# A change to a kernel

A Trainium2 kernel in raw Bass. Each change is traced through the code before it is run; then its result is given, and at the end why.

## The inputs

From the reference program:

~~~python
kernel_name = 'mk_xattn_ffn_d1_seqx_r4_4d04ca'
~~~

The reference program's inputs, by name, type and shape:

~~~text
x: float32 [8, 512, 256]
ctx_1024: float32 [8, 512, 256]
L0_xattn_wq_w: float32 [256, 256]
L0_xattn_wq_b: float32 [256]
L0_xattn_wk_w: float32 [256, 256]
L0_xattn_wk_b: float32 [256]
L0_xattn_wv_w: float32 [256, 256]
L0_xattn_wv_b: float32 [256]
L0_xattn_wo_w: float32 [256, 256]
L0_xattn_wo_b: float32 [256]
L0_ffn_router_w: float32 [8, 256]
L0_ffn_w1: float32 [8, 256, 1024]
L0_ffn_w2: float32 [8, 1024, 256]
~~~

## The kernel

This version passes the check below. Parts that the changes do not touch are left out, as marked.

~~~python
from contextlib import ExitStack
import concourse.bass as bass
from concourse import mybir
F32 = mybir.dt.float32
F16 = mybir.dt.float16
BF16 = mybir.dt.bfloat16
I32 = mybir.dt.int32
U32 = mybir.dt.uint32
ALU = mybir.AluOpType
ACT = mybir.ActivationFunctionType
AX = mybir.AxisListType
P = 128
B, T, D = 8, 512, 256
NH, DH = 16, 16
KC = D // P
TT = T // P
E, HID = 8, 1024
HC = HID // P
N = B * T
REGION = N + P
XW = D
W_CW, W_ID, ROWW = XW, XW + E, XW + E + 1
WSC = 256.0
PARTS = 3
RUNS = ((0, 48, 0, 3), (48, 32, 0, 2), (80, 16, 0, 1))
# ... lines 26 to 38 stand in the diff
    rows_d = nc.dram_tensor("rows_d", [E * REGION, ROWW], F32).ap()
    with ExitStack() as ctx:
        def sb(name, shape, dt=F32):
            return ctx.enter_context(nc.sbuf_tensor(name, shape, dt))
# ... lines 43 to 47 left out
        ident16 = sb("ident16", [P, P], F16)
        tri = sb("tri", [P, P], BF16)
        ones = sb("ones", [P, P], BF16)
        iota_e = sb("iota_e", [P, TT, E])
        region = sb("region", [P, TT, E])
        tok_id = sb("tok_id", [P, B * TT], I32)
        pad_row = sb("pad_row", [P, ROWW])
        wq = sb("wq", [P, KC, D])
# ... lines 56 to 59 left out
        bqk = sb("bqk", [P, 4])
        bvb = sb("bvb", [P, D])
        bob = sb("bob", [P, D])
        xt = sb("xt", [P, TT, D])
        xr = sb("xr", [P, TT, D])
        ct = sb("ct", [P, KC, T])
        xn = sb("xn", [P, TT, D])
# ... lines 67 to 70 left out
        kst = sb("kst", [P, 4, 4, T], BF16)
        vn = sb("vn", [P, TT, D])
        vaug = sb("vaug", [P, 4, TT, 4, 32])
# ... lines 74 to 77 left out
        x1 = sb("x1", [P, TT, D])
        xn2 = sb("xn2", [P, TT, D])
# ... lines 80 to 90 left out
        eps_t = sb("eps_t", [P, 1])
# ... lines 92 to 96 left out
        base = sb("base", [P, 2, E])
        slots = sb("slots", [P, 2 * TT])
        slots_u = sb("slots_u", [P, 2 * TT], U32)
        cnt_i = sb("cnt_i", [P, 4, E], I32)
        cnt_f = sb("cnt_f", [P, 3, E])
        tab = sb("tab_tiles", [P, 2, E + 1], I32)
        wst = sb("wst", [P, 4 * HID])
        wsh = sb("wsh", [P, 8 * HID], F16)
        whl = [sb(f"whl{q}", [P, 8 * HID], F16) for q in range(2)]
        hf = xt[:].rearrange("p a b -> p (a b)")
# ... lines 107 to 113 stand in the diff
        meta_id = sb("meta_id", [P, 1], U32)
        iota_t = sb("iota_t", [P, TN])
        tt_f = wst[:, 0:2 * TN * (E - 1)].rearrange("p (a t e) -> p a t e", a=2, e=E - 1)
        tt_s = wst[:, 2 * HID:2 * HID + 7 * TN].rearrange("p (a t) -> p a t", a=7)
        tile_tab = sb("tile_tab", [P, 2, TN], I32)
        ys = pvs[:, 0:D]
        A = ps("A", [P, 2, T])
# ... lines 121 to 130 stand in the diff
        qk_in = [sem(f"s_qk{g}") for g in range(4)]
        mrow = [sem(f"s_mrow{g}") for g in range(4)]
        wld = [sem(f"s_wld{q}") for q in range(2)]
        def wait(eng, s, value):
            eng.wait_ge(s, value)
            if not isinstance(value, int):
                eng.sem_inc(S["passed"], 1)
        A4 = M[1][:].rearrange("p (q j r) -> p q j r", q=TT, j=4)
        XT16 = M[1][:].bitcast(F16)[:, 0:4 * P]
# ... lines 140 to 143 left out
        def _(sp):
            def load_w(w, src, sem_):
                sp.dma_start(w[:], src.rearrange("(c p) n -> p c n", p=P)).then_inc(sem_, 16)
            def load_x(b):
                sp.dma_start(xt[:], x[bass.ds(b, 1)].rearrange("a (t p) d -> p (a t) d", p=P)).then_inc(S["x_in"], 16)
            def load_ct(b):
                sp.dma_start(ct[:], ctxT[bass.ds(b, 1)].rearrange("a (c p) t -> p (a c) t", p=P)).then_inc(S["ct_in"], 16)
            def store_parts(n, i):
                dst, h = scr[i // 2], i % 2
                for c in range(PARTS):
                    wait(sp, (S["p1"], S["p2"], S["p3"])[c], 4 * n + ORDER.index(i) + 1)
                    at = c if i < 2 else PARTS - 1 - c
                    sp.dma_start(dst[bass.ds(n, 1), 8 * h:8 * h + 8, at].rearrange("a h d t -> (a h) d t"),
                                 parts[:, i, c, :]).then_inc(st_part[i], 16)
            def load_stack(n, g, first):
# ... lines 159 to 162 left out
                for st, src, runs in ((qst, scr[0], RUNS), (kst, scr[1], KRUNS)):
                    for r0, nr, c0, c1 in runs:
                        sp.dma_start(st[r0:r0 + nr, g],
                                     src[bass.ds(n, 1), 4 * g:4 * g + 4, c0:c1].rearrange("a h c d t -> (c d) (a h) t")
                                     ).then_inc(qk_in[g], 16)
            def store_x1(t):
                wait(sp, S["x1_s"], 2 * t + 2)
                sp.dma_start(out[bass.ds(t * T, T)].rearrange("(t p) d -> p t d", p=P), x1[:]).then_inc(S["x1_st"], 16)
            def load_xr(t, first):
                if not first:
                    wait(sp, S["x1_s"], 2 * t)
                sp.dma_start(xr[:], x[bass.ds(t, 1)].rearrange("a (t p) d -> p (a t) d", p=P)).then_inc(S["xr_in"], 16)
            def prep(e, first):
                if not first:
                    wait(sp, S["w_l"], 2 * e)
                sp.dma_start(wst[:, 0:2 * HID].rearrange("p (c n) -> p c n", c=KC),
                             w1[bass.ds(e, 1)].rearrange("a (c p) n -> p (a c) n", p=P)).then_inc(S["w_in"], 16)
                sp.dma_start(wst[:, 2 * HID:4 * HID].rearrange("p (c n) -> p c n", c=HC),
                             w2[bass.ds(e, 1)].rearrange("a (c p) n -> p (a c) n", p=P)).then_inc(S["w_in"], 16)
            def prep_out(e):
                wait(sp, S["w_l"], 2 * e + 2)
# ... lines 184 to 193 stand in the diff
            load_w(wo, woT, S["cin"])
            load_w(rw, rwT, S["cin"])
            for i in ORDER[:3]:
                store_parts(0, i)
            load_stack(0, 0, True)
            store_parts(0, ORDER[3])
            wait(sp, S["xn_s"], TT)
            load_x(1)
# ... lines 202 to 205 left out
            def batch(b, first, last):
                n, t = b + 1, b - 1
                if not first:
                    load_xr(t, first=(isinstance(b, int) and b == 1))
                    load_stack(b, 3, False)
                prep(b, first)
                if not last:
                    for i in ORDER[:2]:
                        store_parts(n, i)
                    wait(sp, S["xn_s"], TT * (n + 1))
# ... lines 216 to 220 left out
                if not last:
                    store_parts(n, ORDER[2])
                    load_stack(n, 0, False)
                    store_parts(n, ORDER[3])
# ... lines 225 to 227 left out
                    load_ct((b + 2) % B)
# ... lines 229 to 231 left out
            with sp.Fori(2, B - 1) as b:
                batch(b, False, False)
            batch(B - 1, False, True)
            store_x1(B - 1)
            wait(sp, S["tabs"], 1)
# ... lines 237 to 250 stand in the diff
                e = sp.value_load(tile_tab[0:1, 1, bass.ds(i, 1)], min_val=0, max_val=E - 1)
                wait(sp, S["y_s"], 2 * i + 2)
                sp.dma_start(meta_cw[:], rows_d[bass.ds(at, P), bass.ds(e + W_CW, 1)],
# ... lines 254 to 266 stand in the diff
            def once(instr, k):
                instr.then_inc(S["ponce"], 1)
                wait(pool, S["ponce"], k)
            once(nc.gpsimd.memset(ident[:], 0.0), 1)
# ... lines 271 to 295 stand in the diff
                wait(pool, S["r_s"], k)
                if not first:
                    wait(pool, st_part[i], 48 * n)
                nc.gpsimd.tensor_copy(parts[:, i, 1, :], rest[:, i % 2, :]).then_inc(S["p2"], 1)
                wait(pool, S["p2"], k)
                nc.gpsimd.tensor_tensor(parts[:, i, 2, :], rest[:, i % 2, :], parts[:, i, 1, :],
                                        ALU.subtract).then_inc(S["p3"], 1)
            def values(n, g, first):
                wait(pool, S["v_sb"], 2 * n + 2)
                if not first:
                    wait(pool, S["pv"], 16 * (n - 1) + 4 * (g + 1))
                c = slice(4 * DH * g, 4 * DH * g + 4 * DH)
                nc.gpsimd.tensor_tensor(vaug[:, g, :, :, 0:DH], vn[:, :, c].rearrange("p t (h d) -> p t h d", h=4),
                                        bvb[:, c].rearrange("p (a h d) -> p a h d", a=1, h=4)
                                        .to_broadcast([P, TT, 4, DH]), ALU.add).then_inc(S["vaug_s"], 1)
            def expert_low(e, k):
                wait(pool, S["w_h"], 16 * e + 8 * k + 8)
                a, hi, lo = wst[:, 2 * HID * k:2 * HID * k + 2 * HID], 4 * HID * k, 4 * HID * k + 2 * HID
                nc.gpsimd.tensor_tensor(wsh[:, lo:lo + 2 * HID], a, wsh[:, hi:hi + 2 * HID],
                                        ALU.subtract).then_inc(S["w_l"], 1)
            def residual(t):
                wait(pool, S["xr_in"], 16 * (t + 1))
                nc.gpsimd.tensor_tensor(xr[:], xr[:], bob[:].rearrange("p (a d) -> p a d", a=1).to_broadcast([P, TT, D]),
                                        ALU.add).then_inc(S["xb"], 1)
            def rows(t, first):
                wait(pool, S["xn2_s"], TT * (t + 1))
                if not first:
                    wait(pool, S["sct"], 128 * t)
                nc.gpsimd.tensor_copy(row16[:, :, 0:D], xn2[:]).then_inc(S["xh"], 1)
                wait(pool, S["xh"], t + 1)
                nc.gpsimd.tensor_tensor(row16[:, :, D:2 * D], xn2[:], row16[:, :, 0:D], ALU.subtract).then_inc(S["xl"], 1)
                nc.gpsimd.tensor_copy(row[:, :, W_ID].bitcast(I32), tok_id[:, bass.ds(t * TT, TT)]).then_inc(S["idw"], 1)
            def scatter(t):
                wait(pool, S["slot"], t + 1)
                wait(pool, S["cw_s"], t + 1)
                wait(pool, S["xl"], t + 1)
                wait(pool, S["idw"], t + 1)
                for c in range(2):
                    for tt in range(TT):
                        pool.indirect_dma_start(
                            rows_d, bass.IndirectOffsetOnAxis(slots_u[:, c * TT + tt:c * TT + tt + 1], axis=0),
# ... lines 337 to 342 stand in the diff
                n, t = b + 1, b - 1
                if not first:
                    values(b, 3, False)
                    residual(t)
                if not last:
                    for i in ORDER:
                        split(n, i, False)
                if not first:
                    wait(pool, S["wprep"], 16 * b)
                expert_low(b, 0)
                if not first:
                    rows(t, first=(isinstance(b, int) and b == 1))
# ... lines 355 to 373 left out
            wait(pool, S["wprep"], 16 * E)
            wait(pool, S["tabs"], 1)
            wait(pool, S["x1_st"], 16 * B)
            def expert(e, q, first, last=False):
                lo = pool.value_load(tab[0:1, 0, bass.ds(e, 1)], min_val=0, max_val=MAXT - 1)
                hi = pool.value_load(tab[0:1, 0, bass.ds(e + 1, 1)], min_val=1, max_val=MAXT)
                if not first and not last:
                    wait(pool, S["s2"], lo)
                    load_weights(e + 1, 1 - q)
                with pool.Fori(lo, hi) as i:
                    wait(pool, S["y_s"], 2 * i + 4)
# ... lines 385 to 391 left out
            expert(E - 2, 0, False)
            expert(E - 1, 1, False, True)
        @block.scalar
# ... lines 395 to 403 stand in the diff
                nc.scalar.activation(lnv[:, k], mv[:, k, :, 1], ACT.Ln, bias=eps_t[:, 0:1]).then_inc(ls, 1)
                act.wait_ge(ls, n + 1)
                nc.scalar.activation(nt[:, k, 0], lnv[:, k], ACT.Exp, scale=-0.5).then_inc(ys_, 1)
            def xnT_copy(n, c, first):
                act.wait_ge(S["xnT_ps"], 2 * n + c + 1)
                if not first and c == 0:
                    act.wait_ge(S["qk_ps"], 4 * n)
                copy(xnT[:, c], M[1][:]).then_inc(S["xnT_sb"], 1)
            def part1(n, i, first, m=2):
                order = ORDER.index(i)
                act.wait_ge(S["qk_ps"], 4 * n + order + 1)
                if not first:
                    act.wait_ge(st_part[i], 48 * n)
                nc.scalar.activation(parts[:, i, 0, :], M[m][:], ACT.Identity, bias=bqk[:, i:i + 1]).then_inc(S["p1"], 1)
            def v_copy(n, h, first, m=2):
                act.wait_ge(S["v_ps"], 2 * n + h + 1)
                if not first and h == 0:
                    act.wait_ge(S["vaug_s"], 4 * n)
                copy(vn[:, 2 * h:2 * h + 2], rows_of(m)).then_inc(S["v_sb"], 1)
            def pv_copy(G, first=False):
# ... lines 424 to 426 left out
                copy(pvs[:], PV[:]).then_inc(S["pve"], 1)
            def attnT_copy(t, c, first):
# ... lines 429 to 431 left out
                copy(attnT[:, c], M[1][:]).then_inc(S["attnT_sb"], 1)
            def xn2T_copy(t, c, first):
# ... lines 434 to 436 left out
                copy(xn2T[:, c], M[1][:]).then_inc(S["xn2T_sb"], 1)
            def lgT_copy(t, first):
                act.wait_ge(S["lgT_ps"], t + 1)
                if not first:
                    act.wait_ge(S["lg_ps"], t)
                copy(lgT[:], M[2][0:E, :]).then_inc(S["lgT_sb"], 1)
# ... lines 443 to 447 left out
            def max_rows(G, g):
                act.wait_ge(S["neg"], 2 * G + 2)
                for c in range(2):
                    act.dma_start(qst[KS + c:KS + c + 1, g].rearrange("a h t -> a (h t)"),
                                  mneg[:, c, :]).then_inc(mrow[g], 16)
            def expert_high(e, c, first):
                if c == 0:
                    act.wait_ge(S["w_in"], 32 * (e + 1))
                    if not first:
                        act.wait_ge(S["wprep"], 16 * e)
                at = T * c + (2 * HID if c >= 4 else 0)
                a = wst[:, T * c:T * c + T]
                nc.scalar.activation(a, a, ACT.Copy, scale=WSC).then_inc(S["w_h"], 1)
                act.wait_ge(S["w_h"], 16 * e + 2 * c + 1)
                copy(wsh[:, at:at + T], a).then_inc(S["w_h"], 1)
            def batch(b, first, last):
# ... lines 464 to 479 stand in the diff
                    if s == 3 and not first:
                        attnT_copy(t, 1, second)
                    if s % 4 == 2 and not (last and s == 14):
# ... lines 483 to 494 stand in the diff
                    for j in range(4):
                        k = (16 * b + s) * 4 + j
                        act.wait_ge(S["b_done"], k + 1)
# ... lines 498 to 504 left out
                    end(s)
            rstd(0, 0)
            part1(0, 2, True, 2)
# ... lines 508 to 513 stand in the diff
            v_copy(0, 1, True, 0)
            max_rows(0, 0)
            batch(0, True, False)
            batch(1, False, False)
            with act.Fori(2, B - 1) as b:
                batch(b, False, False)
            batch(B - 1, False, True)
            t = B - 1
            pv_copy(4 * B - 1)
            attnT_copy(t, 0, False)
            attnT_copy(t, 1, False)
            rstd(t, 1)
            xn2T_copy(t, 0, False)
            xn2T_copy(t, 1, False)
# ... lines 528 to 542 stand in the diff
            def stats_of(src, n, k, tt, wait):
                if wait is not None:
                    dve.wait_ge(*wait)
                v.bn_stats(stats[:, k, tt], src[:, tt]).then_inc(S[("bn", "bn2")[k]], 1)
            def aggregate(n, k):
                for tt in range(TT):
                    wait(dve, S[("bn", "bn2")[k]], TT * n + tt + 1)
                    v.bn_aggr(mv[:, k, tt], stats[:, k, tt]).then_inc(S[("ag", "ag2")[k]], 1)
            def newton(n, k, step):
                y, a, b_, c_, r = (nt[:, k, m] for m in range(5))
                nw = S[("nw", "nw2")[k]]
                if step == 0:
                    dve.wait_ge(S[("y0", "y02")[k]], n + 1)
                    v.tensor_tensor(a, y, y, ALU.mult).then_inc(nw, 1)
                    return
                dve.wait_ge(nw, 4 * n + step)
                if step == 1:
                    v.scalar_tensor_tensor(b_, mv[:, k, :, 1], EPS, a, ALU.add, ALU.mult).then_inc(nw, 1)
                if step == 2:
# ... lines 562 to 572 stand in the diff
                order = ORDER.index(i)
                dve.wait_ge(S["p1"], 4 * n + order + 1)
                if not (first and order < 2):
                    dve.wait_ge(S["p3"], 4 * n + order - 1)
                v.scalar_tensor_tensor(rest[:, i % 2, :], M[m][:], bqk[:, i:i + 1], parts[:, i, 0, :],
                                       ALU.add, ALU.subtract).then_inc(S["r_s"], 1)
# ... lines 579 to 582 left out
            def negate(G):
                dve.wait_ge(S["maxT"], G + 1)
                v.tensor_scalar(mneg[:, 0, :], M[0][0:16, 0:P], -1.0, None, ALU.mult).then_inc(S["neg"], 1)
                dve.wait_ge(S["neg"], 2 * G + 1)
                v.scalar_tensor_tensor(mneg[:, 1, :], M[0][0:16, 0:P], -1.0, mneg[:, 0, :], ALU.mult,
                                       ALU.subtract).then_inc(S["neg"], 1)
            def attend(G, g, b, first):
                dve.wait_ge(S["pvt"], G + 1)
                v.reciprocal(rec[:], A4[:, :, :, DH]).then_inc(S["rec_s"], 1)
                dve.wait_ge(S["rec_s"], G + 1)
                if not first and g == 0:
                    dve.wait_ge(S["attnT_ps"], 2 * b)
                v.tensor_tensor(attn[:, :, 64 * g:64 * g + 64].rearrange("p q (j d) -> p q j d", j=4),
                                A4[:, :, :, 0:DH], rec[:].rearrange("p q (j a) -> p q j a", a=1)
                                .to_broadcast([P, TT, 4, DH]), ALU.mult).then_inc(S["attn_g"], 1)
            def add_residual(t, h, first):
# ... lines 599 to 602 left out
                v.tensor_tensor(x1[:, 2 * h:2 * h + 2], rows_of(2), xr[:, 2 * h:2 * h + 2], ALU.add).then_inc(S["x1_s"], 1)
# ... lines 604 to 640 left out
            def weigh(t, step, first):
# ... lines 642 to 666 left out
                if step == 11:
                    if not first:
                        dve.wait_ge(S["sct"], 128 * t)
# ... lines 670 to 672 left out
            def place(t, step, first):
# ... lines 674 to 683 left out
                if step == 3:
                    i_ = v.tensor_tensor(rt[:, 12], rt[:, 11], rt[:, 4], ALU.mult)
                if step == 4:
                    i_ = v.tensor_tensor(rt[:, 13], rt[:, 11], rt[:, 9], ALU.mult)
                if step == 5:
                    i_ = v.tensor_reduce(slots[:], rt[:, 12:14].rearrange("p a t e -> p (a t) e"), AX.X, ALU.add)
                if step == 6:
                    if not first:
                        dve.wait_ge(S["sct"], 128 * t)
                    v.tensor_copy(slots_u[:], slots[:]).then_inc(S["slot"], 1)
                    return
                if step == 7:
                    i_ = v.tensor_copy(base[:, 1], base[:, 0])
                i_.then_inc(S["plc"], 1)
            def batch(b, first, last):
                n, t = b + 1, b - 1
                second = isinstance(b, int) and b == 1
                def middle(s):
                    if s % 4 == 2 and not (last and s == 14):
# ... lines 703 to 709 stand in the diff
                        normalise(xn, xt, n, 0, (S["xnT_ps"], 2 * n))
                    if s in QK_STEPS and not last:
# ... lines 712 to 720 stand in the diff
                            place(t, k, second)
                for s in range(STEPS):
# ... lines 723 to 742 stand in the diff
                            for k in range(*WEIGH_AT.get((s, j), (0, 0))):
                                weigh(t, k, second)
                            for k in range(*PLACE_AT.get((s, j), (0, 0))):
                                place(t, k, second)
# ... lines 747 to 749 left out
            for tt in range(TT):
                stats_of(xt, 0, 0, tt, (S["x_in"], 16))
            aggregate(0, 0)
# ... lines 753 to 762 stand in the diff
                if h == 3:
                    negate(0)
            batch(0, True, False)
            batch(1, False, False)
            with dve.Fori(2, B - 1) as b:
                batch(b, False, False)
            batch(B - 1, False, True)
            t = B - 1
            attend(4 * B - 1, 3, t, False)
            add_residual(t, 0, False)
            add_residual(t, 1, False)
            for j in range(TT):
                stats_of(x1, t, 1, j, (S["x1_s"], 2 * t + 2))
# ... lines 776 to 778 left out
            normalise(xn2, x1, t, 1, (S["xl"], t))
# ... lines 780 to 786 left out
            def link(i_):
                nonlocal kf
                kf += 1
                i_.then_inc(S["fin"], 1)
                dve.wait_ge(S["fin"], kf)
            dve.wait_ge(S["plc"], (PT - 1) * B)
# ... lines 793 to 801 left out
            v.tensor_copy(tab[:, 1, 0:E], cnt_i[:, 0]).then_inc(S["tabs"], 1)
            def over_tiles(a):
                return a.rearrange("p (a e) -> p a e", a=1).to_broadcast([P, TN, E - 1])
            dve.wait_ge(S["w_l"], 2 * E)
# ... lines 806 to 816 left out
            v.tensor_copy(tile_tab[:, 1], tt_s[:, 0]).then_inc(S["tabs"], 1)
            dve.wait_ge(S["qk_ps"], 4 * B)
            v.memset(xT[:], 0.0).then_inc(S["xT_s"], 1)
            v.memset(hh, 0.0).then_inc(S["hh_s"], 2)
            v.memset(hl, 0.0).then_inc(S["hl_s"], 2)
            v.memset(ys, 0.0).then_inc(S["y_s"], 2)
            dve.wait_ge(S["xT_s"], 1)
            dve.wait_ge(S["hh_s"], 2)
            dve.wait_ge(S["hl_s"], 2)
            dve.wait_ge(S["tabs"], 1)
            last = dve.value_load(tab[0:1, 0, E:E + 1], min_val=8, max_val=MAXT)
            def xT_copy(i):
                dve.wait_ge(S["t_ps"], i + 1)
                v.tensor_copy(xT[:], XT16).then_inc(S["xT_s"], 1)
            def h_split(i, wait_s2):
                for k in range(2):
                    c = slice(T * k, T * k + T)
                    dve.wait_ge(S["gelu"], 2 * i + k + 3)
                    if wait_s2:
                        dve.wait_ge(S["s2"], i)
                    v.tensor_copy(hh[:, c], hf[:, c]).then_inc(S["hh_s"], 1)
                    dve.wait_ge(S["hh_s"], 2 * i + k + 3)
                    v.tensor_tensor(hl[:, c], hf[:, c], hh[:, c], ALU.subtract).then_inc(S["hl_s"], 1)
            def y_scale(i):
                dve.wait_ge(S["s2"], i + 1)
                dve.wait_ge(S["meta"], 32 * i + 32)
                dve.wait_ge(S["scat"], 16 * i + 16)
                v.tensor_copy(meta_id[:], meta_in[:]).then_inc(S["y_s"], 1)
                v.tensor_scalar(ys, PV[:, 0:D], meta_cw[:, 0:1], 1.0 / WSC, ALU.mult,
                                ALU.mult).then_inc(S["y_s"], 1)
# ... lines 847 to 851 left out
                y_scale(i - 1)
                h_split(i, True)
            y_scale(last - 1)
# ... lines 855 to 861 stand in the diff
                for tt in range(TT):
                    i_ = tr(M[1][:, P * tt:P * tt + P], xn[:, tt, P * c:P * c + P], ident[:])
                i_.then_inc(S["xnT_ps"], 1)
            def qk_piece(n, i, after, m=2):
                if after is not None:
                    pe.wait_ge(*after)
                if i >= 2:
                    pe.wait_ge(S["ct_in"], 16 * (n + 1))
                else:
                    pe.wait_ge(S["xnT_sb"], 2 * n + 2)
                w, src = ((wq, xnT), (wk, ct))[i // 2]
                h = i % 2
                for c in range(KC):
                    i_ = mm(M[m][:], w[:, c, P * h:P * h + P], src[:, c, :], start=(c == 0), stop=(c == KC - 1))
                i_.then_inc(S["qk_ps"], 1)
            def v_piece(n, h, after, m=2):
                pe.wait_ge(*after)
                for q in range(2):
                    t_ = 2 * h + q
                    for c in range(KC):
                        i_ = mm(rows_of(m)[:, q], ct[:, c, P * t_:P * t_ + P], wv[:, c, :], start=(c == 0), stop=(c == KC - 1))
                i_.then_inc(S["v_ps"], 1)
            def max_piece(G, par, after):
                pe.wait_ge(*after)
                pe.wait_ge(S["red"], 16 * G + 16)
                tr(M[0][0:16, 0:P], mx[:, par].rearrange("p h t -> p (h t)"), ident[:]).then_inc(S["maxT"], 1)
# ... lines 888 to 913 left out
            def lgT_piece(t, after):
                pe.wait_ge(*after)
                pe.wait_ge(S["xn2T_sb"], 2 * t + 2)
                for c in range(KC):
                    i_ = mm(M[2][0:E, :], rw[:, c, :], xn2T[:, c, :], start=(c == 0), stop=(c == KC - 1))
                i_.then_inc(S["lgT_ps"], 1)
# ... lines 920 to 964 left out
            def batch(b, first, last):
                n, t = b + 1, b - 1
                second = isinstance(b, int) and b == 1
                def middle(s):
                    if s % 4 == 2 and not (last and s == 14):
                        G = 4 * b + s // 4 + 1
                        after = (S["neg"], 2 * G)
                        if s == 2 and not (first or second):
# ... lines 973 to 980 left out
                    if s == 4 and not last:
                        xnT_piece(n, 0, (S["xnT_sb"], 2) if first else (S["attnT_sb"], 2 * t + 2))
                    if s == 5 and not last:
                        xnT_piece(n, 1, (S["xnT_sb"], 2 * n + 1))
                    if s == 6:
# ... lines 986 to 992 stand in the diff
                def end(s):
                    if s in QK_STEPS and not last:
                        k = QK_STEPS.index(s)
                        after = ((S["v_sb"], 2 * b + 2), (S["r_s"], 4 * n + 1),
                                 (S["r_s"], 4 * n + 2) if first else (S["x1_s"], 2 * t + 2), (S["r_s"], 4 * n + 3))[k]
                        qk_piece(n, ORDER[k], after)
                    if s == 3 and not first:
                        attnT_piece(t, 1, (S["attnT_sb"], 2 * t + 1))
                    if s == 4 and not first:
                        o_piece(t, 0, (S["v_sb"], 2 * b + 2) if last else (S["r_s"], 4 * n + 2))
                    if s == 5 and not first:
                        o_piece(t, 1, (S["x1_s"], 2 * t + 1))
# ... lines 1005 to 1019 stand in the diff
                            score_a(b, s + LEAD, j)
                        score_b(b, s, j, first)
                        if j == 1:
                            middle(s)
                            if not (first and s == 0):
                                values(b, s - 1, first)
# ... lines 1026 to 1038 stand in the diff
                if h == 3:
                    max_piece(0, 0, (S["v_sb"], 2))
            batch(0, True, False)
            batch(1, False, False)
            with pe.Fori(2, B - 1) as b:
                batch(b, False, False)
            batch(B - 1, False, True)
            t = B - 1
            values(B, -1, False)
            pvt_piece(4 * B - 1, (S["attn_g"], 4 * B - 1))
            attnT_piece(t, 0, (S["attn_g"], 4 * B))
            attnT_piece(t, 1, (S["attnT_sb"], 2 * t + 1))
            o_piece(t, 0, (S["lgT_sb"], t))
            o_piece(t, 1, (S["x1_s"], 2 * t + 1))
            xn2T_piece(t, 0, (S["attnT_sb"], 2 * t + 2))
            xn2T_piece(t, 1, (S["xn2T_sb"], 2 * t + 1))
            lgT_piece(t, (S["x1_s"], 2 * t + 2))
# ... lines 1056 to 1062 stand in the diff
                i_.then_inc(S["t_ps"], 1)
            def up(i, q):
                pe.wait_ge(S["xT_s"], i + 2)
                for k in range(2):
                    pe.wait_ge(S["gelu"], 2 * i + k + 1)
                    for m in range(4):
                        hc = 4 * k + m
                        terms = [(wp, c, xp) for c in range(KC) for wp, xp in ((0, 0), (0, 1), (1, 0))]
                        for z, (wp, c, xp) in enumerate(terms):
# ... lines 1072 to 1074 left out
                    i_.then_inc(S["s1"], 1)
            def down(i, q):
                pe.wait_ge(S["y_s"], 2 * i + 2)
                for k in range(2):
                    pe.wait_ge(S["hl_s"], 2 * i + k + 3)
                    for m in range(4):
                        hc = 4 * k + m
                        for z, (hp, wp) in enumerate(((hh, 0), (hh, 1), (hl, 0))):
                            at = (4 + 2 * wp) * HID + D * hc
                            i_ = mm(PV[:, 0:D], hp[:, P * hc:P * hc + P], whl[q][:, at:at + D],
                                    start=(hc == 0 and z == 0), stop=(hc == HC - 1 and z == 2))
                i_.then_inc(S["s2"], 1)
            pe.wait_ge(S["tabs"], 1)
            pe.wait_ge(S["pve"], 4 * B)
            pe.wait_ge(S["xn2T_sb"], 2 * B)
            pe.wait_ge(S["red"], 64 * B)
# ... lines 1091 to 1110 left out
                expert(pair, 0, False)
                expert(pair, 1, False)
            last = pe.value_load(tab[0:1, 0, E:E + 1], min_val=8, max_val=MAXT)
            down(last - 1, 1)
# ... lines 1115 to 1123 stand in the diff
def kernel(x, ctx_1024, L0_xattn_wq_w, L0_xattn_wq_b, L0_xattn_wk_w, L0_xattn_wk_b, L0_xattn_wv_w, L0_xattn_wv_b,
           L0_xattn_wo_w, L0_xattn_wo_b, L0_ffn_router_w, L0_ffn_w1, L0_ffn_w2):
    import numpy as np
    import concourse.bacc as bacc
    from concourse.bass_utils import run_bass_kernel_spmd
    arrays = {
        "x": x, "ctxT": np.transpose(np.asarray(ctx_1024), (0, 2, 1)),
        "wqT": np.asarray(L0_xattn_wq_w).T, "wkT": np.asarray(L0_xattn_wk_w).T,
        "wvT": np.asarray(L0_xattn_wv_w).T, "woT": np.asarray(L0_xattn_wo_w).T,
        "bq": L0_xattn_wq_b, "bk": L0_xattn_wk_b, "bv": L0_xattn_wv_b, "bo": L0_xattn_wo_b,
# ... lines 1134 to 1141 left out
    out = nc.dram_tensor("out_rows", (N + P, D), F32, kind="ExternalOutput").ap()
# ... lines 1143 to 1145 left out
~~~

## The check

Each version is built for the chip and then run in the instruction-level simulator with its race detector on. The run must end, and the outputs must be finite and agree with the reference within bounds. A version can fail by a data race, a semaphore race, a deadlock, NaN or inf, wrong values, a read of memory that it has not written, or a refusal by the build. The simulator fills memory that was never written with NaN and refuses most reads of bytes that still belong to an earlier tile.

## Change 1, to the kernel above

~~~diff
--- before.py
+++ after.py
@@ -26,13 +26,13 @@
 KRUNS = ((0, 48, 0, 3), (48, 32, 1, 3), (80, 16, 2, 3))
 ORDER = (2, 3, 0, 1)
 KS, KM = 96, 98
-QK_STEPS = (1, 2, 6, 7)
+QK_STEPS = (1, 3, 6, 7)
 HIGH_STEPS = (4, 5, 6, 7, 8, 10, 11, 13)
 STEPS = 16
 LEAD = 6
 EPS = 1e-5
 MAXT = 2 * N // P + E
-TN = MAXT + 2
+TN = MAXT + 3
 def build(nc, x, ctxT, wqT, wkT, wvT, woT, bq, bk, bv, bo, rwT, w1, w2, out):
     scr = [nc.dram_tensor(f"scr_{n}", [B, NH, PARTS, DH, T], BF16).ap() for n in "qk"]
     wsp = nc.dram_tensor("wsp", [E, P, 8 * HID], F16).ap()
@@ -107,7 +107,8 @@
         hh = xnT[:].rearrange("p a b -> p (a b)").bitcast(F16)[:, 0:HID]
         hl = xnT[:].rearrange("p a b -> p (a b)").bitcast(F16)[:, HID:2 * HID]
         xrow = sb("xrow", [P, XW])
-        xrow16 = xrow[:].bitcast(F16)
+        xrow2 = xn[:, 0]
+        xrow16 = xrow2.bitcast(F16)
         xT = sb("xT", [P, 4 * P], F16)
         meta_cw = sb("meta_cw", [P, 1])
         meta_in = sb("meta_in", [P, 1], U32)
@@ -121,10 +122,10 @@
         Bp = ps("Bp", [P, 2, T])
         PV = ps("PV", [P, T])
         M = [ps(f"M{m}", [P, T]) for m in range(3)]
-        names = """consts cin cin_k c_exp x_in xr_in ct_in bn ag lnv_s y0 nw xn_s xnT_ps xnT_sb qk_ps p1 r_s p2 p3
+        names = """consts cin cin_k cin_q c_exp x_in xr_in ct_in bn ag lnv_s y0 nw xn_s xnT_ps xnT_sb qk_ps p1 r_s p2 p3
             v_ps v_sb vaug_s a_done red b_done exp pv pve pvt rec_s attn_g attnT_ps attnT_sb o_ps x1_s xb x1_st
             bn2 ag2 lnv2 y02 nw2 xn2_s xh xl xn2T_ps xn2T_sb lgT_ps lgT_sb lg_ps rtc ex mask_s cw_s rank_ps slot
-            idw sct maxT neg fin fin2 tabs padd w_in w_s w_h w_l wst_s wprep xrow_in t_ps xT_s s1 gelu hh_s hl_s s2 y_s
+            idw sct maxT neg fin fin2 tabs padd w_in w_s w_h w_l wst_s wprep xrow_in xrow_s t_ps xT_s s1 gelu hh_s hl_s s2 y_s
             meta scat outinit ponce wgt plc passed""".split()
         S = {k: sem("s_" + k) for k in names}
         st_part = [sem(f"s_st{i}") for i in range(4)]
@@ -184,10 +185,9 @@
                 sp.dma_start(wsp[bass.ds(e, 1)].rearrange("a p n -> p (a n)"), wsh[:]).then_inc(S["wprep"], 16)
             load_w(wk, wkT, S["cin_k"])
             load_ct(0)
-            load_x(0)
-            for i, (bias, h) in enumerate(((bq, 0), (bq, 1), (bk, 0), (bk, 1))):
-                sp.dma_start(bqk[:, i:i + 1], bias[h * P:h * P + P].rearrange("(p a) -> p a", a=1)).then_inc(S["cin_k"], 16)
-            load_w(wq, wqT, S["cin"])
+            for i, bias in enumerate((bk, bq)):
+                sp.dma_start(bqk[:, 2 - 2 * i:4 - 2 * i], bias.rearrange("(h p) -> p h", p=P),
+                             allow_slow_non_contiguous=True).then_inc(S["cin_k"], 16)
             load_w(wv, wvT, S["cin"])
             for t_, bias in ((bvb, bv), (bob, bo)):
                 sp.dma_start(t_[:], bias.rearrange("(a n) -> a n", a=1).to_broadcast([P, D])).then_inc(S["cin"], 16)
@@ -237,14 +237,12 @@
             for e in range(E):
                 c = sp.value_load(tab[0:1, 1, e:e + 1], min_val=0, max_val=N)
                 sp.dma_start(rows_d[bass.ds(c + e * REGION, P)], pad_row[:]).then_inc(S["padd"], 16)
-            wait(sp, S["padd"], 16 * E)
             wait(sp, S["tabs"], 2)
-            wait(sp, S["sct"], 16 * 2 * TT * B)
             def row_at(i):
                 return sp.value_load(tile_tab[0:1, 0, bass.ds(i, 1)], min_val=0, max_val=E * REGION - P)
-            def load_row(i):
-                at = row_at(i)
-                wait(sp, S["xT_s"], i + 1)
+            def load_row(i, at):
+                if not isinstance(i, int) or i:
+                    wait(sp, S["xrow_s"], i)
                 sp.dma_start(xrow[:], rows_d[bass.ds(at, P), 0:XW]).then_inc(S["xrow_in"], 16)
             def load_meta(i):
                 at = row_at(i)
@@ -254,13 +252,17 @@
                              allow_slow_non_contiguous=True).then_inc(S["meta"], 16)
                 sp.dma_start(meta_in[:], rows_d[bass.ds(at, P), W_ID:W_ID + 1].bitcast(U32),
                              allow_slow_non_contiguous=True).then_inc(S["meta"], 16)
-            load_row(0)
-            load_row(1)
+            at0, at1, at2 = (row_at(i) for i in range(3))
             last = sp.value_load(tab[0:1, 0, E:E + 1], min_val=8, max_val=MAXT)
+            wait(sp, S["padd"], 16 * E)
+            wait(sp, S["sct"], 16 * 2 * TT * B)
+            load_row(0, at0)
+            load_row(1, at1)
+            load_row(2, at2)
             with sp.Fori(0, last) as i:
-                load_row(i + 2)
+                load_row(i + 3, row_at(i + 3))
                 load_meta(i)
-            wait(sp, S["xrow_in"], last * 16 + 32)
+            wait(sp, S["xrow_in"], last * 16 + 48)
             wait(sp, S["scat"], last * 16 + 16)
         @block.gpsimd
         def _(pool):
@@ -271,25 +273,25 @@
             once(nc.gpsimd.affine_select(out=ident[:], in_=ident[:], compare_op=ALU.not_equal, fill=1.0, base=0,
                                          pattern=[[-1, P]], channel_multiplier=1), 2)
             once(nc.gpsimd.tensor_copy(ident16[:], ident[:]), 3)
-            once(nc.gpsimd.memset(ones[:], 1.0), 4)
+            once(nc.gpsimd.memset(eps_t[:], EPS), 4)
+            once(nc.gpsimd.memset(ones[:], 1.0), 5)
             once(nc.gpsimd.affine_select(out=tri[:], in_=ones[:], compare_op=ALU.is_ge, fill=0.0, base=-1,
-                                         pattern=[[1, P]], channel_multiplier=-1), 5)
+                                         pattern=[[1, P]], channel_multiplier=-1), 6)
+            once(nc.gpsimd.memset(kst[KS:KM], 1.0), 7)
+            wait(pool, S["cin_q"], 16)
+            once(nc.gpsimd.tensor_scalar(wq[:], wq[:], DH ** -0.5, None, ALU.mult), 8)
+            wait(pool, S["cin_k"], 16 * 3)
+            nc.gpsimd.tensor_scalar(bqk[:, 0:2], bqk[:, 0:2], DH ** -0.5, None, ALU.mult).then_inc(S["consts"], 1)
+            once(nc.gpsimd.memset(vaug[:], 1.0), 9)
             once(nc.gpsimd.iota(iota_e[:], [[0, TT], [1, E]], base=0, channel_multiplier=0,
-                                allow_small_or_imprecise_dtypes=True), 6)
-            once(nc.gpsimd.iota(tok_id[:], [[P, B * TT]], base=0, channel_multiplier=1), 7)
-            once(nc.gpsimd.memset(pad_row[:], 0.0), 8)
-            once(nc.gpsimd.iota(pad_row[:, W_ID:W_ID + 1].bitcast(I32), [[1, 1]], base=N, channel_multiplier=1), 9)
-            once(nc.gpsimd.memset(kst[KS:KM], 1.0), 10)
-            once(nc.gpsimd.memset(vaug[:], 1.0), 11)
-            once(nc.gpsimd.memset(base[:], 0.0), 12)
-            once(nc.gpsimd.memset(eps_t[:], EPS), 13)
-            once(nc.gpsimd.tensor_scalar(region[:], iota_e[:], float(REGION), None, ALU.mult), 14)
+                                allow_small_or_imprecise_dtypes=True), 10)
+            once(nc.gpsimd.iota(tok_id[:], [[P, B * TT]], base=0, channel_multiplier=1), 11)
+            once(nc.gpsimd.memset(pad_row[:], 0.0), 12)
+            once(nc.gpsimd.iota(pad_row[:, W_ID:W_ID + 1].bitcast(I32), [[1, 1]], base=N, channel_multiplier=1), 13)
+            once(nc.gpsimd.memset(base[:], 0.0), 14)
+            once(nc.gpsimd.tensor_scalar(region[:], iota_e[:], float(REGION), None, ALU.mult), 15)
             once(nc.gpsimd.iota(iota_t[:], [[1, TN]], base=0, channel_multiplier=0,
-                                allow_small_or_imprecise_dtypes=True), 15)
-            wait(pool, S["cin"], 16 * 6)
-            wait(pool, S["cin_k"], 16 * 5)
-            once(nc.gpsimd.tensor_scalar(wq[:], wq[:], DH ** -0.5, None, ALU.mult), 16)
-            nc.gpsimd.tensor_scalar(bqk[:, 0:2], bqk[:, 0:2], DH ** -0.5, None, ALU.mult).then_inc(S["consts"], 1)
+                                allow_small_or_imprecise_dtypes=True), 16)
             pool.dma_start(out[N:N + P], pad_row[:, 0:D]).then_inc(S["scat"], 16)
             def split(n, i, first):
                 k = 4 * n + ORDER.index(i) + 1
@@ -337,6 +339,7 @@
                             row[:, tt, :], None).then_inc(S["sct"], 16)
             for i in ORDER:
                 split(0, i, True)
+            wait(pool, S["cin"], 16 * 5)
             for g in range(4):
                 values(0, g, True)
             def batch(b, first, last):
@@ -395,9 +398,11 @@
         def _(act):
             def copy(dst, src):
                 return nc.scalar.activation(dst, src, ACT.Copy)
+            act.dma_start(xt[:], x[0:1].rearrange("a (t p) d -> p (a t) d", p=P)).then_inc(S["x_in"], 16)
+            act.dma_start(wq[:], wqT.rearrange("(c p) n -> p c n", p=P)).then_inc(S["cin_q"], 16)
             act.preload_act_table_set("natural_log_exp_and_others")
-            act.wait_ge(S["consts"], 1)
-            act.wait_ge(S["cin_k"], 16 * 5)
+            act.wait_ge(S["ponce"], 4)
+            act.wait_ge(S["cin_k"], 16 * 3)
             def rstd(n, k):
                 agg, ls, ys_ = ((S["ag"], S["lnv_s"], S["y0"]), (S["ag2"], S["lnv2"], S["y02"]))[k]
                 act.wait_ge(agg, TT * (n + 1))
@@ -464,16 +469,16 @@
                 n, t = b + 1, b - 1
                 second = isinstance(b, int) and b == 1
                 def middle(s):
-                    if s == 1 and not last:
+                    if s == 2 and not last:
                         rstd(n, 0)
                     if s == 3 and not first:
                         attnT_copy(t, 0, second)
                     if s in (4, 5) and not last:
                         xnT_copy(n, s - 4, False)
-                    if s == 7 and not first:
-                        rstd(t, 1)
                     if s == 9 and not first:
                         xn2T_copy(t, 0, second)
+                    if s == 10 and not first:
+                        lgT_copy(t, second)
                 def end(s):
                     if s in QK_STEPS and not last:
                         part1(n, ORDER[QK_STEPS.index(s)], False)
@@ -483,12 +488,12 @@
                         max_rows(4 * b + s // 4 + 1, (s // 4 + 1) % 4)
                     if s == 9 and not first:
                         xn2T_copy(t, 1, second)
-                    if s == 10 and not first:
-                        lgT_copy(t, second)
-                    if s == 12 and not first:
+                    if s == 6 and not first:
+                        rstd(t, 1)
+                    if s == 11 and not first:
                         router_exp(t, second)
-                    if s in (12, 14) and not last:
-                        v_copy(n, s // 2 - 6, False)
+                    if s in (14, 15) and not last:
+                        v_copy(n, s - 14, False)
                     if s in HIGH_STEPS:
                         expert_high(b, HIGH_STEPS.index(s), first)
                 for s in range(STEPS):
@@ -508,6 +513,7 @@
             part1(0, 3, True, 0)
             for c in range(KC):
                 xnT_copy(0, c, True)
+            act.wait_ge(S["consts"], 1)
             part1(0, 0, True, 2)
             part1(0, 1, True, 0)
             v_copy(0, 0, True, 2)
@@ -528,15 +534,24 @@
             lgT_copy(t, False)
             router_exp(t, False)
             act.wait_ge(S["xn_s"], TT * B)
+            act.wait_ge(S["xnT_ps"], 2 * B)
             nc.scalar.activation(warm[:], eps_t[:, 0:1], ACT.Gelu).then_inc(S["gelu"], 2)
             act.wait_ge(S["tabs"], 1)
             last = act.value_load(tab[0:1, 0, E:E + 1], min_val=8, max_val=MAXT)
+            def row_copy(i):
+                act.wait_ge(S["xrow_in"], 16 * i + 16)
+                if not isinstance(i, int) or i:
+                    act.wait_ge(S["t_ps"], i)
+                copy(xrow2, xrow[:]).then_inc(S["xrow_s"], 1)
+            row_copy(0)
+            row_copy(1)
             with act.Fori(0, last) as i:
                 for k in range(2):
                     act.wait_ge(S["s1"], 2 * i + k + 1)
                     act.wait_ge(S["hl_s"], 2 * i + k + 1)
                     nc.scalar.activation(hf[:, T * k:T * k + T], A[:, k, :], ACT.Gelu,
                                          scale=1.0 / WSC).then_inc(S["gelu"], 1)
+                row_copy(i + 2)
         @block.vector
         def _(dve):
             v = nc.vector
@@ -562,11 +577,11 @@
                     v.tensor_scalar(c_, b_, -0.5, 1.5, ALU.mult, ALU.add).then_inc(nw, 1)
                 if step == 3:
                     v.tensor_tensor(r, y, c_, ALU.mult).then_inc(nw, 1)
-            def normalise(dst, src, n, k, wait):
+            def normalise(dst, src, n, k, wait, tiles=range(TT)):
                 dve.wait_ge(S[("nw", "nw2")[k]], 4 * n + 4)
                 if wait is not None:
                     dve.wait_ge(*wait)
-                for tt in range(TT):
+                for tt in tiles:
                     v.tensor_scalar(dst[:, tt], src[:, tt], mv[:, k, tt, 0:1], nt[:, k, 4, tt:tt + 1],
                                     ALU.subtract, ALU.mult).then_inc(S[("xn_s", "xn2_s")[k]], 1)
             def part_rest(n, i, first, m=2):
@@ -703,7 +718,7 @@
                         negate(4 * b + s // 4 + 1)
                     if s == 2 and not first:
                         attend(4 * b - 1, 3, t, False)
-                    if s in (6, 10, 14):
+                    if s in (6, 11, 14):
                         attend(4 * b + s // 4 - 1, s // 4 - 1, b, first)
                 def end(s):
                     if s == 3 and not last:
@@ -712,9 +727,9 @@
                         part_rest(n, ORDER[QK_STEPS.index(s)], False)
                     if s in (4, 5) and not first:
                         add_residual(t, s - 4, second)
-                    if s == 8 and not first:
-                        normalise(xn2, x1, t, 1, None if second else (S["xl"], t))
-                    if s == 11 and not first:
+                    if s == 7 and not first:
+                        normalise(xn2, x1, t, 1, None if second else (S["xl"], t), range(3))
+                    if s == 10 and not first:
                         route(t, 0)
                     if s == 15 and not first:
                         for k in range(4, PT):
@@ -723,20 +738,22 @@
                     for j in range(4):
                         if not last or s + LEAD < STEPS:
                             reduce(b, s + LEAD, j)
-                        if s == 0 and not last:
+                        if s == 1 and not last:
                             stats_of(xt, n, 0, j, (S["x_in"], 16 * (n + 1)) if j == 0 else None)
-                        if s == 1 and j == 0 and not last:
+                        if s == 2 and j == 0 and not last:
                             aggregate(n, 0)
-                        if s == 2 and not last:
+                        if s == 3 and not last:
                             newton(n, 0, j)
                         if s == 5 and j >= 2 and not first:
                             stats_of(x1, t, 1, j - 2, (S["x1_s"], 2 * t + 1))
                         if s == 6 and j < 2 and not first:
                             stats_of(x1, t, 1, j + 2, (S["x1_s"], 2 * t + 2))
-                        if s == 7 and j == 0 and not first:
+                        if s == 6 and j == 3 and not first:
                             aggregate(t, 1)
-                        if s == 8 and not first:
+                        if s == 7 and not first:
                             newton(t, 1, j)
+                        if s == 8 and j == 0 and not first:
+                            normalise(xn2, x1, t, 1, None, range(3, TT))
                         if not first:
                             for k in range(*ROUTE_AT.get((s, j), (0, 0))):
                                 route(t, k)
@@ -753,10 +770,12 @@
             for k in range(4):
                 newton(0, 0, k)
             normalise(xn, xt, 0, 0, None)
-            dve.wait_ge(S["cin_k"], 16 * 5)
-            dve.wait_ge(S["consts"], 1)
+            dve.wait_ge(S["cin_k"], 16 * 3)
             for i, m in zip(ORDER, (2, 0, 2, 0)):
+                if i == ORDER[2]:
+                    dve.wait_ge(S["consts"], 1)
                 part_rest(0, i, True, m)
+            dve.wait_ge(S["ponce"], 16)
             for h in range(LEAD):
                 for j in range(4):
                     reduce(0, h, j)
@@ -855,7 +874,7 @@
         @block.tensor
         def _(pe):
             mm, tr = nc.tensor.matmul, nc.tensor.transpose
-            pe.wait_ge(S["cin_k"], 16 * 5)
+            pe.wait_ge(S["cin_k"], 16 * 3)
             def xnT_piece(n, c, after):
                 pe.wait_ge(*after)
                 pe.wait_ge(S["xn_s"], TT * (n + 1))
@@ -986,7 +1005,9 @@
                         pvt_piece(4 * b, (S["attnT_sb"], 2 * t + 2) if last else (S["xnT_sb"], 2 * n + 2))
                     if s == 9 and not first:
                         xn2T_piece(t, 0, (S["attn_g"], 4 * b + 1))
-                    if s == 10:
+                    if s == 10 and not first:
+                        lgT_piece(t, (S["x1_s"], 2 * t + 2) if last else (S["r_s"], 4 * n + 4))
+                    if s == 11:
                         pvt_piece(4 * b + 1, (S["attn_g"], 4 * b + 1) if first else (S["xn2T_sb"], 2 * t + 2))
                     if s == 14:
                         pvt_piece(4 * b + 2, (S["attn_g"], 4 * b + 2))
@@ -1005,15 +1026,13 @@
                     if s == 9 and not first:
                         xn2T_piece(t, 1, (S["xn2T_sb"], 2 * t + 1))
                     if s == 10 and not first:
-                        lgT_piece(t, (S["x1_s"], 2 * t + 2) if last else (S["r_s"], 4 * n + 4))
-                    if s == 11 and not first:
                         lg_piece(t, (S["neg"], 2 * (4 * b + 3) + 2))
-                    if s == 12 and not last:
+                    if s == 14 and not last:
                         v_piece(n, 0, (S["r_s"], 4 * n + 4) if first else (S["lgT_sb"], t + 1))
-                    if s == 14 and not last:
-                        v_piece(n, 1, (S["v_sb"], 2 * n + 1))
                     if s == 14 and not first:
                         rank_piece(t, None if last else (S["neg"], 2 * (4 * b + 4) + 2))
+                    if s == 15 and not last:
+                        v_piece(n, 1, (S["v_sb"], 2 * n + 1))
                 for s in range(STEPS):
                     for j in range(4):
                         if not last or s + LEAD < STEPS:
@@ -1026,13 +1045,16 @@
                     end(s)
             qk_piece(0, 2, None, 2)
             qk_piece(0, 3, None, 0)
-            pe.wait_ge(S["consts"], 1)
+            pe.wait_ge(S["ponce"], 6)
             for c in range(KC):
                 xnT_piece(0, c, (S["xn_s"], TT) if c == 0 else (S["xnT_sb"], 1))
+            pe.wait_ge(S["consts"], 1)
             qk_piece(0, 0, (S["r_s"], 1), 2)
             qk_piece(0, 1, (S["r_s"], 2), 0)
+            pe.wait_ge(S["cin"], 16 * 5)
             v_piece(0, 0, (S["r_s"], 3), 2)
             v_piece(0, 1, (S["r_s"], 4), 0)
+            pe.wait_ge(S["ponce"], 9)
             for h in range(LEAD):
                 for j in range(4):
                     score_a(0, h, j)
@@ -1056,7 +1078,7 @@
             lg_piece(t, (S["slot"], t))
             rank_piece(t)
             def turn(i):
-                pe.wait_ge(S["xrow_in"], 16 * i + 16)
+                pe.wait_ge(S["xrow_s"], i + 1)
                 pe.wait_ge(S["xT_s"], i + 1)
                 for c in range(4):
                     i_ = tr(XT16[:, P * c:P * c + P], xrow16[:, P * c:P * c + P], ident16[:])
@@ -1115,9 +1137,9 @@
 RT = 15
 WT = 12
 PT = 8
-ROUTE_AT = {(12, 0): (1, 3), (12, 1): (3, 5), (12, 2): (5, 7), (12, 3): (7, 9), (13, 0): (9, 11), (13, 1): (11, 13),
-            (13, 2): (13, 15)}
-WEIGH_AT = {(13, 3): (0, 2), (14, 0): (2, 4), (14, 1): (4, 5), (14, 2): (5, 7), (14, 3): (7, 8), (15, 0): (8, 10),
+ROUTE_AT = {(11, 0): (1, 2), (11, 1): (2, 3), (11, 2): (3, 4), (11, 3): (4, 5), (12, 0): (5, 7), (12, 1): (7, 8),
+            (12, 2): (8, 10), (12, 3): (10, 11), (13, 0): (11, 12), (13, 1): (12, 13), (13, 2): (13, 15)}
+WEIGH_AT = {(13, 3): (0, 1), (14, 0): (1, 3), (14, 1): (3, 4), (14, 2): (4, 6), (14, 3): (6, 8), (15, 0): (8, 10),
             (15, 1): (10, 12)}
 PLACE_AT = {(15, 2): (0, 2), (15, 3): (2, 4)}
 _INS = ["x", "ctxT", "wqT", "wkT", "wvT", "woT", "bq", "bk", "bv", "bo", "rwT", "w1", "w2"]
~~~

### Trace

1. The diff in order.
- QK_STEPS goes from (1,2,6,7) to (1,3,6,7). TN becomes MAXT+3 = 64+8+3 = 75.
- xrow2 = xn[:, 0] is new, and xrow16 now views it.
- Semaphores cin_q and xrow_s are added.
- x(0) and wq load from the ScalarE queue. The bqk loads become two DMAs.
- Row loads run three ahead, gated by xrow_s. ScalarE copies xrow to xrow2.
- The Pool constants are reordered under ponce, and the waits on consts, cin and cin_k are split up.
- Moved by a step or so: rstd, stats, aggregate, newton, normalise, lgT, lg, pvt(4b+1), attend, v pieces, router_exp and the ROUTE and WEIGH tables.

2. Load counts.
- cin_k receives wk and two bias loads: 48, equal to every `16 * 3`.
- cin receives wv, bvb, bob, wo and rw: 80, equal to `16 * 5`.
- cin_q receives 16.
- For i=0, bk goes to bqk[:, 2:4]; for i=1, bq goes to [:, 0:2]. Column h holds bias[h*128+p], the old layout.
- x_in reaches 16 from ScalarE. SP's load_x(1) comes only after xn_s TT, hence after DVE has read xt. The counts agree and no two x loads overlap.

3. Does each constant still have a guard?
- eps_t is ponce 4, and ScalarE waits for 4 before rstd.
- ident, ident16, ones and tri end at 6; PE waits for 6 before xnT_piece(0).
- kst ones are 7 and scaled wq is 8. Pool waits for both before the bqk scaling that increments consts, and PE waits for consts before qk_piece(0,0) and later scores.
- vaug is 9; PE waits for 9 before the scores, and Pool itself waits before values.
- iota_e, region, base and iota_t end at 16; DVE waits for 16 before the batches.
- pad_row: Pool's own DMA follows 16. SP's pad DMAs follow tabs, which DVE raises after its wait for 16.
- wv, wo and rw on PE are closed by cin 80 before v_piece. bvb and bob on Pool are closed by cin 80 before values.

4. bqk is scaled in place in columns 0:2 while ScalarE and DVE read columns 2 and 3 for i=2,3. The bytes are disjoint. part1(0,0) follows ScalarE's consts wait. On DVE, `if i == ORDER[2]` means i == 0, so consts is waited for before column 0 is read. No race remains there.

5. M[2] chain in a middle batch.
- qk k0 waits v_sb 2b+2; k1 at s=3 waits r_s 4n+1.
- o0 at s=4 waits r_s 4n+2; o1 waits x1_s 2t+1.
- k2 waits x1_s 2t+2; k3 waits r_s 4n+3.
- lgT in middle(10) waits r_s 4n+4, and xn2T_sb 2t+2 from ScalarE's end(9).
- v0 at s=14 waits lgT_sb t+1; v1 at s=15 waits v_sb 2n+1, which ScalarE makes in end(14).
Each writer waits for the last reader. In batch 0, k1 waits r_s 5, k2 r_s 6 and v0 r_s 8; each is produced earlier in program order. In the last batch lgT waits x1_s 2t+2, also right.

6. M[1] chain: pvt(4b) at s=6, attend at 6, xn2T0 waits attn_g 4b+1, xn2T1 waits xn2T_sb 2t+1, pvt(4b+1) at s=11 waits xn2T_sb 2t+2, attend at s=11 (11//4 = 2, the same G and g as before), pvt(4b+2) at s=14 waits attn_g 4b+2. The order holds. pv_copy's wait and step are left out; its next group is complete only at s=12, after pvt at 11.

7. M[0]: max_piece at s=10 has G = 4b+3. lg_piece, now in end(10), waits neg 2(4b+3)+2, which DVE produces in middle(10), and ScalarE's lgT_copy is in middle(10). No engine needs a later step of another. The max_piece at s=14 waits red 16G+16 with G = 4b+4, whose last reduce is at (13,3); route still ends at (13,2). So route's reads of M[0] precede it on DVE. Route's inner lines are left out.

8. Are all router steps issued once and in order? ROUTE_AT gives 1,2,3,4 | 5-6,7,8-9,10 | 11,12,13-14, making 15 with step 0. WEIGH_AT gives 0 | 1-2,3,4-5,6-7 | 8-9,10-11, making 12. PLACE_AT is unchanged. Could router_exp in end(11) block on a DVE step at (12,0)? ScalarE has finished its s=11 exps by then, and DVE's reduce there needs PE score_a, which follows those exps; no cycle shows.

9. Normalisation for the next batch: DVE stats at s=1, aggregate at (2,0), ScalarE rstd in middle(2), newton at s=3, normalise in end(3), PE xnT in middle(4). For x1: tiles 0,1 at (5,2),(5,3) need x1_s 2t+1 from end(4); tiles 2,3 at (6,0),(6,1) need 2t+2 from end(5); aggregate at (6,3); rstd in ScalarE end(6) after part1; newton at s=7; tiles 0-2 in end(7) with the xl wait, tile 3 at (8,0). xn2_s gains 3+1 = 4 per batch, as rows and xn2T expect. The result y is still intact for tile 3, since rstd writes only nt[...,0], newton's next run is a batch later.

10. SP order: load_ct for the next context must follow v_ps 2n+2, now at s=15 instead of 14. Would anything at s=15 need what SP issues after it? Stack group 1 of n is first needed at s=14, already before the old v piece 1; group 2 is first needed at s=2 of the next batch. Lines 225 to 231 are partly hidden, but this delay adds no dependency on s=15.

11. Expert rows, first trips. load_row(0) fills xrow, xrow_in 16. row_copy(0) makes xrow_s 1. load_row(1) waits 1, xrow_in 32. turn(0) waits xrow_s 1, giving t_ps 1. row_copy(1) waits xrow_in 32 and t_ps 1, making xrow_s 2; load_row(2) waits 2. Overwriting xrow2 is always behind the transpose that reads it, and xrow behind the copy.

12. Middle trip: ScalarE's row_copy(i+2) needs t_ps i+2, turn(i+1), which needs xrow_s i+2 from trip i-1 and xT_s i+2. SP's load_row(i+3) waits xrow_s i+3 before load_meta(i). Does gelu(i) need meta(i)? It needs up(i) and h_split(i-1), which needs at most y_scale(i-2), so meta(i-2). No cycle.

13. Last trip: row_copy(last+1) needs t_ps last+1, turn(last). The old load_row(last+1) waited xT_s last+2, so turn(last) was already issued. load_row(last+2) waits xrow_s last+2, made there. Loads number last+3, matching `last * 16 + 48`. Index last+2 ≤ 74 < 75. tt_f needs 2*75*7 = 1050 of 2048 columns, and tt_s 525 of 2048.

14. xn[:, 0] as target: ScalarE waits xn_s TT*B and xnT_ps 2*B, so the last normalise and last transposes are over. xn[:, 0] is 256 fp32, i.e. 512 fp16, as four transposes need.

15. The copy is fp32 over fp16 pairs. An fp32 NaN or inf exponent would need fp16 exponent 31, absent in normalised values. Small low parts make fp32 subnormal words; even if flushed, only low-part corrections of about 2^-12 vanish. The Trainium skill does not name Copy when it says how ScalarE treats them. Tile `last` was already transposed and copied by DVE before, while ScalarE now also copies last and last+1, whose results feed no output.

16. Weighing: the riskiest new access is ScalarE's write to xrow2, closed by `act.wait_ge(S["t_ps"], i)` and the xnT_ps wait. Residual risk lies in the hidden router and PE loop lines and the look-ahead copy. The forecast is a pass.

Verdict before the run: it passes the check (chance of passing: 79 in 100).

### Result

The version passed the check.

## Why change 1 passed

A near version deadlocked:

~~~text
DeadlockException: Deadlock detected!
simulate(): machine quiescent with 20 timeline(s) still parked — deadlock:
  core 0 I-1630: parked on SemWait { wait: SyncWait { sync_type: semaphore, id: 126, ant_name: Some("s_b_done"), wait_mode: sem_ge_imm, wait_value: Some(49), wait_reg: None }, receive_overhead_ns: 4 }
  core 0 I-177: parked on SemWait { wait: SyncWait { sync_type: semaphore, id: 121, ant_name: Some("s_v_ps"), wait_mode: sem_ge_imm, wait_value: Some(4), wait_reg: None }, receive_overhead_ns: 0 }
[cut]
~~~

From that version to this one:

~~~diff
--- before.py
+++ after.py
@@ -720,5 +720,5 @@
                         attend(4 * b - 1, 3, t, False)
                     if s in (6, 11, 14):
-                        attend(4 * b + s // 4 - 1 + (s == 11), s // 4 - 1 + (s == 11), b, first)
+                        attend(4 * b + s // 4 - 1, s // 4 - 1, b, first)
                 def end(s):
                     if s == 3 and not last:
~~~

The move of the `4 * b + 1` group from s = 10 to s = 11 could most easily have broken the PE and DVE pairing. DVE now has `if s in (6, 11, 14):` with `attend(4 * b + s // 4 - 1, s // 4 - 1, b, first)`. Since 11 // 4 = 10 // 4 = 2, it still handles G = 4b+1, g = 1, and waits pvt 4b+2. PE supplies that at s = 11 with `pvt_piece(4 * b + 1, ...)`.

The near version adds `(s == 11)` to both arguments. In batch 0 that is attend(2, 2, ...), which waits `S["pvt"]` at 3. PE has issued only groups 0 and 1; group 2 comes at s = 14. DVE stops in middle(11), before the remaining reduces of that step. PE then likely starves in its scores, whose waits are left out.

The message agrees: b_done 49 is k = 48, batch 0, s = 12, j = 0, where ScalarE waits for scores. v_ps 4 is the second v piece of n = 1, which PE issues only at s = 15; the parked waiter is likely SP's context load. The printed part does not name the pvt wait. The rule comes from the code: a wait count must be reached by an increment that does not itself depend on the waiter.

The trace in hindsight. The forecast was right. Step 6 decided it: it recomputed 11 // 4 = 2 and matched attend with pvt at s = 11.

Step 9 is false in "The result y is still intact": normalise reads `nt[:, k, 4, tt:tt + 1]`, which is r; y is index 0.

Step 15 is false in "only low-part corrections of about 2^-12 vanish". A word is fp32-subnormal when its upper fp16 is below 2^-17 in size; in a high-part pair, flushing would also lose the even neighbour's full value.

Step 8's cycle argument rests on hidden exp, score and reduce lines; steps 6, 7 and 10 also lean on left-out lines. The pass settles these orders and the look-ahead rows for the simulator. ScalarE's subnormal handling on a chip: not run.

To carry over. When a consumer and its producer move to another step of a software pipeline, and the group index is computed from the step number, recompute the index at the new step and check that the awaited count is issued by then.
